# A change to a kernel

A Trainium2 kernel in raw Bass. Each change is traced through the code before it is run; then its result is given, and at the end why.

## The inputs

From the reference program:

~~~python
kernel_name = 'mk_pixart_seq_d2_seqx_r4_36a305'
~~~

The reference program's inputs, by name, type and shape:

~~~text
x: float32 [8, 256, 256]
cond_1024: float32 [8, 256]
ctx_768: float32 [8, 120, 192]
L0_xcond_ln1_w: float32 [256]
L0_xcond_ln1_b: float32 [256]
L0_xcond_g1_w: float32 [256, 256]
L0_xcond_g1_b: float32 [256]
L0_xcond_b1_w: float32 [256, 256]
L0_xcond_b1_b: float32 [256]
L0_xcond_ln2_w: float32 [256]
L0_xcond_ln2_b: float32 [256]
L0_xcond_g2_w: float32 [256, 256]
L0_xcond_g2_b: float32 [256]
L0_xcond_b2_w: float32 [256, 256]
L0_xcond_b2_b: float32 [256]
L0_xcond_sa_wq: float32 [256, 1024]
L0_xcond_sa_wkv: float32 [256, 2048]
L0_xcond_sa_wo: float32 [1024, 256]
L0_xcond_sa_bo: float32 [256]
L0_xcond_ca_lnc_w: float32 [192]
L0_xcond_ca_lnc_b: float32 [192]
L0_xcond_ca_wq: float32 [256, 1024]
L0_xcond_ca_wkv: float32 [192, 2048]
L0_xcond_ca_wo: float32 [1024, 256]
L0_xcond_ca_bo: float32 [256]
L0_xcond_ff_w1: float32 [256, 1024]
L0_xcond_ff_b1: float32 [1024]
L0_xcond_ff_w2: float32 [1024, 256]
L0_xcond_ff_b2: float32 [256]
L1_xcond_W_ada: float32 [256, 1536]
L1_xcond_b_ada: float32 [1536]
L1_xcond_W_qkv: float32 [256, 768]
L1_xcond_b_qkv: float32 [768]
L1_xcond_W_proj: float32 [256, 256]
L1_xcond_b_proj: float32 [256]
L1_xcond_W_ctx: float32 [192, 256]
L1_xcond_b_ctx: float32 [256]
L1_xcond_W_q: float32 [256, 256]
L1_xcond_W_k: float32 [256, 256]
L1_xcond_W_v: float32 [256, 256]
L1_xcond_W_out: float32 [256, 256]
L1_xcond_b_out: float32 [256]
L1_xcond_W_fc1: float32 [256, 1024]
L1_xcond_b_fc1: float32 [1024]
L1_xcond_W_fc2: float32 [1024, 256]
L1_xcond_b_fc2: float32 [256]
~~~

## The kernel

This version passes the check below. Parts that the changes do not touch are left out, as marked.

~~~python
from contextlib import ExitStack
import numpy as np
import concourse.bass as bass
from concourse import mybir
F32 = mybir.dt.float32
F16 = mybir.dt.float16
ALU = mybir.AluOpType
ACT = mybir.ActivationFunctionType
AX_X = mybir.AxisListType.X
P = 128
NB, N, D = 8, 256, 256
KD = D // P
TT = N // P
H = 16
NC, DC = 120, 192
TURNS = NB // 2
HI, LO = 0, 1
PARTS = ((HI, HI), (HI, LO), (LO, HI))
W_SCALE = 64.0
P_SCALE = 1024.0
CHUNK = 1024
COLS = {}
def _columns():
    at = 0
    for name, c in (("ln1_w", 2), ("ln1_b", 2), ("ln2_w", 2), ("ln2_b", 2), ("g1_b", 2), ("b1_b", 2),
                    ("g2_b", 2), ("b2_b", 2), ("lnc_w", 2), ("lnc_b", 2), ("ff_b1", 8), ("b_ada", 12),
                    ("b_qk", 4), ("b_ctx", 2), ("b_fc1", 8)):
        COLS[name] = at
        at += c
    return at
NCOLS = _columns()
class Stage:
    def __init__(self, nc, ctx, index, name, kind, coef, eps, DH=0, cross=False, rope=False, gelu=None, order=0):
        self.index, self.name, self.kind, self.coef, self.eps = index, name, kind, coef, eps
        self.cross, self.rope, self.gelu, self.order = cross, rope, gelu, order
        self.att = kind == "att"
        def sem(what):
            return ctx.enter_context(nc.semaphore(f"{name}_{what}"))
        if self.att:
            self.DH = DH
            self.NK = NC if cross else N
            self.KP = NC if cross else P
            self.KT = self.NK // self.KP
            self.TH = P // DH
            self.M = H * DH // P
            self.HU = 4 if cross else 2
            self.HG = 256 // DH
            self.NG = H // self.HG
            self.UI = self.HG // self.HU
            self.U = self.NG * TT * self.UI
            self.NO = self.NG * TT
            self.ahead = 4 if cross else 6
            self.NQK = self.M
            self.NV = (2 * self.KT) if DH == 64 else 1
            self.s_ready = sem("s_ready")
            self.max_ready = sem("max_ready")
            self.p_ready = sem("p_ready")
            self.pt_ready = sem("pt_ready")
            self.pt_hi = sem("pt_hi")
            self.pt_copied = sem("pt_copied")
            self.av_done = sem("av_done")
            self.rinv_ready = sem("rinv_ready")
            self.o_ready = sem("o_ready")
            self.oT_hi = sem("oT_hi")
            self.oT_done = sem("oT_done")
            self.v_hi = sem("v_hi")
            self.v_ready = sem("v_ready")
            self.vbias = DH == 16 and not cross
            if self.vbias:
                self.v_raw = sem("v_raw")
            self.qk_raw = sem("qk_raw")
            self.qk_out = sem("qk_out")
            if rope:
                self.rope_step = sem("rope_step")
            if cross:
                self.ctx_in = [sem(f"ctx_in{k}") for k in (0, 1)]
                self.chat_ready = sem("chat_ready")
                self.c_f32 = sem("c_f32")
                self.c_hi = sem("c_hi")
                self.cT_ready = sem("cT_ready")
                if rope:
                    self.ctx_stats = sem("ctx_stats")
                    self.ctx_sums = sem("ctx_sums")
                    self.ctx_veps = sem("ctx_veps")
                    self.ctx_rstd = sem("ctx_rstd")
                else:
                    self.c_raw = sem("c_raw")
        else:
            self.g_f32 = sem("g_f32")
            self.g_hi = sem("g_hi")
            self.g_ready = sem("g_ready")
    def stats(self, whose):
        return [(whose, w, 0) for w in ["LN"] + ["CN"] * self.cross]
    def norms(self):
        return [("next", w, 0) for w in ["LX"] + ["CX"] * self.cross]
    def inputs(self):
        return [("next", w, j) for w, j in [("LNT", 0)] + [("CT", 0)] * self.cross
                + [("CP", 0)] * (self.cross and not self.rope)
                + ([("QK", j) for j in range(self.NQK)] if self.att else [])]
    def values(self):
        return [("next", "V", j) for j in range(self.NV)] if self.att else []
    def at_time(self, n):
        return [(what, n - lag) for what, lag in (("S", 0), ("T", 2), ("E", 0), ("AV", 4)) if 0 <= n - lag < self.U]
    def head(self):
        return [("next",) + s for n in range(self.ahead) for s in self.at_time(n)] if self.att else []
    def first_steps(self):
        return ([("next", "W", (self, c)) for c in range(self.chunks)] + self.stats("next") + self.norms()
                + self.inputs() + self.values() + self.stats("later") + self.head())
    def steps(self, nxt, later, heavy=None):
        split = [("own", "W", (heavy, c)) for c in range(heavy.chunks)] if heavy else []
        side = nxt.inputs() if nxt else []
        norms = nxt.norms() if nxt else []
        values = nxt.values() if nxt else []
        stats = later.stats("later") if later else []
        out = []
        if not self.att:
            out = [("own", "F1", 0)] + norms + [("own", "F1", j) for j in range(1, 4)] + side
            if nxt and nxt.att:
                return out + values + nxt.head() + [("own", "WO", 0)] + stats + split
            return out + [("own", "WO", 0)] + stats + split
        follows = nxt.ahead if nxt and nxt.att else 0
        first_side = self.ahead + 1
        last_side = self.U + (1 if nxt and nxt.att and nxt.rope else -1)
        slots = max(1, min(len(side), last_side - first_side))
        first_value = first_side + slots
        value_slots = max(self.U + 3, first_value + 1) - first_value
        end = self.U + max(4, follows)
        due = []
        for n in range(end):
            both = [("own",) + s for s in self.at_time(n)]
            if 0 <= n - self.U < follows:
                both += [("next",) + s for s in nxt.at_time(n - self.U)]
            main = [s for what in ("S", "T", "E") for s in both if s[1] == what]
            products = [s for s in both if s[1] == "AV"]
            if n >= self.ahead:
                out += main
                if n == self.ahead:
                    out += norms
                if n == self.U:
                    out += stats
                if split:
                    out.append(split.pop(0))
                if first_side <= n < first_side + slots:
                    k = n - first_side
                    out += side[k * len(side) // slots:(k + 1) * len(side) // slots]
                if first_value <= n < first_value + value_slots:
                    k = n - first_value
                    out += values[k * len(values) // value_slots:(k + 1) * len(values) // value_slots]
                while due and due[0][0] <= n:
                    out.append(("own", "OT", due.pop(0)[1]))
                out += products
            if 4 <= n < self.U + 4 and (n - 4) % self.UI == self.UI - 1:
                due.append((n + 2, (n - 4) // self.UI))
        out += [("own", "OT", n) for _, n in due]
        return out + [("own", "WO", 0)] + split
JOBS = ("LNT", "CT", "CP", "QK", "V", "OT", "F1", "WO")
def count_jobs(steps):
    return sum(s[1] in JOBS for s in steps)
def build(nc, x_dram, ctx_dram, condT, cols, ropes, rows, weights, out):
    with ExitStack() as ctx:
        def sb(name, shape, dtype=F32):
            return ctx.enter_context(nc.sbuf_tensor(name, shape, dtype))
        def sem(name):
            return ctx.enter_context(nc.semaphore(name))
        stages = [
            Stage(nc, ctx, 0, "sa0", "att", 0, 1e-5, DH=64, rope=True, order=0),
            Stage(nc, ctx, 1, "ca0", "att", 0, 1e-5, DH=64, cross=True, rope=True, order=1),
            Stage(nc, ctx, 2, "ff0", "ffn", 1, 1e-5, gelu=ACT.Gelu),
            Stage(nc, ctx, 3, "sa1", "att", 2, 1e-6, DH=16, order=2),
            Stage(nc, ctx, 4, "ca1", "att", 3, 1e-6, DH=16, cross=True, order=3),
            Stage(nc, ctx, 5, "ff1", "ffn", 4, 1e-6, gelu=ACT.Gelu_apprx_tanh),
        ]
        xs = [x_dram] + [nc.dram_tensor(f"x_after_{st.name}", [NB, N, D], F32, kind="Internal").ap()
                       for st in stages[:-1]] + [out]
        coef_dram = nc.dram_tensor("coefs", [5, NB, P, 4], F32, kind="Internal").ap()
        WSIZE = 8192
        wsplit = [sb(f"wsplit{k}", [P, 2, WSIZE], F16) for k in (0, 1)]
        wload = [sb(f"wload{k}", [P, CHUNK]) for k in (0, 1)]
        chunks = []
        for st in stages:
            pieces = {}
            for src, k, n, at in weights[st.index].values():
                for kt in range(k):
                    col_, rows_ = at + kt * n, min(P, src.shape[0] - kt * P)
                    pieces.setdefault(col_ // CHUNK, []).append(
                        (col_ % CHUNK, rows_, n, src[kt * P:kt * P + rows_, :]))
            chunks.append([pieces[c] for c in sorted(pieces)])
            st.chunks = len(pieces)
        colsb = sb("colsb", [P, NCOLS])
        condsb = sb("condsb", [P, KD, NB])
# ... lines 191 to 211 left out
        cRaw = sb("cRaw", [P, 2, 2, NC], F16)
        stats = sb("stats", [P, TT, 6])
        mv = sb("mv", [P, TT, 2])
        veps = sb("veps", [P, TT])
# ... lines 216 to 236 left out
        def bank(name):
            return ctx.enter_context(nc.psum_tensor(name, [P, 512], F32))
# ... lines 239 to 256 left out
        ln_rstd = sem("ln_rstd")
        xhat_ready = sem("xhat_ready")
        xb_ready = sem("xb_ready")
        h_f32 = sem("h_f32")
# ... lines 261 to 265 left out
        blank0 = sem("blank0")
        y_ready = sem("y_ready")
        pj_ready = sem("pj_ready")
        pj_free = [sem(f"pj_free{k}") for k in (0, 1)]
        mod_w = {name: kbd[name == "W_ada"][:, :, :].rearrange("p h n -> p (h n)") for name, *_ in weights["mod"]}
        def wview(st, name):
            k, n, at = weights[st.index][name][1:4]
            return wsplit[st.index % 2][:, :, at:at + k * n].rearrange("p s (k n) -> p s k n", k=k)
        def vview(t):
            st = t.st
            return vaug[t.par][:, :, 0:st.KT * H * (st.DH + 1)].rearrange("p s (t h d) -> p s t h d", t=st.KT, h=H)
        def kview(t):
            flat = kbd[t.par][:, :, :].rearrange("p h n -> p (h n)")
            return flat[:, 0:H * t.st.NK].rearrange("p (h n) -> p h n", h=H)
        class Batch:
            def __init__(self, st, i, par):
                self.st, self.i, self.par = st, i, par
                self.B = 2 * i + par
                self.G = 2 * i + (par + NB * st.index)
                self.GP = i + TURNS * st.index
        class Jobs:
            def __init__(self, i, per_turn, at):
                self.i, self.per_turn, self.at = i, per_turn, at
            def slot(self):
                j, self.at = self.at, self.at + 1
                return j % 2, self.i * (self.per_turn // 2) + j // 2, self.i * self.per_turn + j + 1
        def chunks_before(st, c):
            return sum(len(x) for x in chunks[:st.index]) + c
        def loads_before(st, c):
            g = chunks_before(st, c)
            flat = [x for stage_chunks in chunks for x in stage_chunks]
            return sum(len(x) for x in flat[g % 2:g:2])
        def walk(eng, run, enter, begin=None):
            enter(stages[0])
            jobs = Jobs(0, 0, 0)
            run(None, Batch(stages[0], 0, 0), Batch(stages[0], 0, 1), jobs, stages[0].first_steps())
            at = jobs.at
            for s, st in enumerate(stages):
                per = count_jobs(st.steps(st, st))
                if begin:
                    begin(st)
                with eng.Fori(0, TURNS - 1) as i:
                    run(Batch(st, i, 0), Batch(st, i, 1), Batch(st, i + 1, 0), Jobs(i, 2 * per, at),
                        st.steps(st, st))
                    run(Batch(st, i, 1), Batch(st, i + 1, 0), Batch(st, i + 1, 1), Jobs(i, 2 * per, at + per),
                        st.steps(st, st))
                at += (NB - 2) * per
                i = TURNS - 1
                nxt = stages[s + 1] if s + 1 < len(stages) else None
                first, second = (Batch(nxt, 0, 0), Batch(nxt, 0, 1)) if nxt else (None, None)
                run(Batch(st, i, 0), Batch(st, i, 1), first, Jobs(0, 0, at), st.steps(st, nxt, nxt))
                at += per
                if nxt:
                    enter(nxt)
                run(Batch(st, i, 1), first, second, Jobs(0, 0, at), st.steps(nxt, nxt))
                at += count_jobs(st.steps(nxt, nxt))
        block = ctx.enter_context(nc.Block())
        @block.sync
        def _(sp):
            sp.dma_start(colsb[:, :], cols).then_inc(param_in, 16)
            sp.dma_start(condsb[:, :, :], condT).then_inc(param_in, 16)
            sp.dma_start(ropesb[:, :, :], ropes).then_inc(param_in, 16)
            sp.dma_start(rowsb[:, :, :], rows.partition_broadcast(P)).then_inc(param_in, 16)
            for name, k, n, at, src in weights["mod"]:
                sp.dma_start(mod_w[name][:, at:at + k * n].rearrange("p (k n) -> p k n", k=k),
                             src.rearrange("(k p) n -> p k n", p=P)).then_inc(mod_w_in, 16)
            def load_x(t, b):
                st = t.st
                if not (st.index == 0 and b is t.par):
                    sp.wait_ge(xhat_ready, t.G - 1)
                    sp.wait_ge(xb_ready, t.G - 1)
                    sp.wait_ge(h_ready, t.G - 1)
                if st.index:
                    sp.wait_ge(stored[t.par], 16 * (t.GP - TURNS + 1) + 1)
                sp.dma_start(xt[t.par][:, :, :], xs[st.index][b].rearrange("(t p) d -> p t d", p=P))\
                    .then_inc(x_in[t.par], 16)
                sp.dma_start(coef[t.par][:, :], coef_dram[st.coef, b]).then_inc(x_in[t.par], 16)
                if st.cross:
                    if b is not t.par:
                        sp.wait_ge(st.chat_ready, t.B - 1)
                    sp.dma_start(ctxt[t.par][0:NC, :], ctx_dram[b]).then_inc(st.ctx_in[t.par], 16)
            def store_y(t, b):
                sp.wait_ge(y_ready, t.G + 1)
                sp.dma_start(xs[t.st.index + 1][b].rearrange("(t p) d -> p t d", p=P), yt[t.par][:, :, :])\
                    .then_inc(stored[t.par], 16)
            for par in (0, 1):
                sp.sem_inc(stored[par], 1)
            sp.wait_ge(coef_ready, 1)
# ... lines 354 to 357 left out
            for s, st in enumerate(stages):
                nxt = stages[s + 1] if s + 1 < len(stages) else None
                with sp.Fori(0, TURNS - 1) as i:
                    for par in (0, 1):
# ... lines 362 to 370 left out
        def _(pool):
# ... lines 372 to 378 left out
            g.memset(epsb[:, 1, :], stages[3].eps)
            g.memset(halfpow[:, :], -0.5).then_inc(ident_step, 1)
            pool.wait_ge(ident_step, 3)
            g.affine_select(out=ident[:, :], in_=ident[:, :], compare_op=ALU.not_equal, fill=1.0, base=0,
                            pattern=[[-1, P]], channel_multiplier=1).then_inc(ident_step, 1)
            g.affine_select(out=headmask[:, :], in_=headmask[:, :], compare_op=ALU.is_ge, fill=0.0, base=0,
                            pattern=[[-16, 8]], channel_multiplier=1).then_inc(ident_step, 1)
            pool.wait_ge(ident_step, 5)
            g.affine_select(out=headmask[:, :], in_=headmask[:, :], compare_op=ALU.is_ge, fill=0.0, base=15,
                            pattern=[[16, 8]], channel_multiplier=-1).then_inc(ident_step, 1)
            pool.wait_ge(ident_step, 6)
            def blank(st, par):
                t = Batch(st, 0, par)
                g.memset(kbd[par][:, :, :], 0.0)
                for kt in range(st.KT):
                    g.memset(vview(t)[:, HI, kt, :, st.DH], 1.0)
                    last = g.memset(vview(t)[:, LO, kt, :, st.DH], 0.0)
                last.then_inc(kv_blank, 1)
                pool.wait_ge(kv_blank, 2 * st.order + par + 1)
            def enter(st):
                if st.att:
                    if st.index:
                        pool.wait_ge(y_ready, NB * st.index - 1)
                    else:
                        pool.wait_ge(mod_mm, 1)
                    blank(st, 0)
                    if st.index == 0:
                        blank(st, 1)
            def norm_rstd(t):
                pool.wait_ge(ln_sums, t.G + 1)
                g.tensor_tensor(veps[:, :], mv[:, :, 1], epsb[:, t.st.index // 3, :], ALU.add)\
                    .then_inc(ln_veps, 1)
                pool.wait_ge(ln_veps, t.G + 1)
                g.tensor_tensor(rstd[:, :], veps[:, :], halfpow[:, :], ALU.pow).then_inc(ln_rstd, 1)
            def add_bias(t):
                pool.wait_ge(x_in[t.par], 32 * (t.GP + 1))
                pool.wait_ge(xhat_ready, t.G + 1)
                g.tensor_tensor(xb[t.par][:, :, :], xt[t.par][:, :, :],
                                rowsb[:, t.st.index, :].unsqueeze(1).to_broadcast([P, TT, D]), ALU.add)\
                    .then_inc(xb_ready, 1)
            def ctx_norm_rstd(t):
                st = t.st
                pool.wait_ge(st.ctx_sums, t.B + 1)
                g.tensor_tensor(cveps[0:NC, :], cmv[0:NC, 1:2], epsb[0:NC, 0, 0:1], ALU.add)\
                    .then_inc(st.ctx_veps, 1)
                pool.wait_ge(st.ctx_veps, t.B + 1)
                g.tensor_tensor(crstd[0:NC, :], cveps[0:NC, :], halfpow[0:NC, 0:1], ALU.pow)\
                    .then_inc(st.ctx_rstd, 1)
            def finish_qk(t, j):
                st, B = t.st, t.B
                kv = kview(t)
                if st.rope:
                    isk = j % 2
                    cols_ = st.NK if isk else N
                    m = 2 * (j // 2)
                    view = lambda buf: buf[:, 0:2 * cols_].rearrange("p (m n) -> p m n", m=2)
                    pool.wait_ge(st.qk_raw, B * st.NQK + j + 1)
                    sin = ropesb[:, 3 if isk else 1, 0:cols_].unsqueeze(1).to_broadcast([P, 2, cols_])
                    g.tensor_tensor(view(sh[j % 2]), view(sh[j % 2]), sin, ALU.mult).then_inc(st.rope_step, 1)
                    pool.wait_ge(st.rope_step, B * st.NQK + j + 1)
                    if not isk:
                        g.tensor_tensor(qT[t.par][:, m:m + 2, :], view(t1[j % 2]), view(sh[j % 2]), ALU.add)\
                            .then_inc(st.qk_out, 1)
                    else:
                        for hh in (0, 1):
                            r = slice(64 * hh, 64 * hh + 64)
                            dst = kv[r, 2 * m + hh:2 * m + 4:2, :]
                            last = g.tensor_tensor(dst, view(t1[j % 2])[r], view(sh[j % 2])[r], ALU.add)
                        last.then_inc(st.qk_out, 1)
                        pool.wait_ge(st.qk_out, B * st.NQK + j + 1)
                elif j == 1:
                    pool.wait_ge(st.qk_raw, B * 2 + 2)
                    for m in (0, 1):
                        last = g.tensor_tensor(
                            kv[:, 8 * m:8 * m + 8, :],
                            ksb[:, m, 0:st.NK].unsqueeze(1).to_broadcast([P, 8, st.NK]),
                            headmask[:, :].unsqueeze(2).to_broadcast([P, 8, st.NK]), ALU.mult)
                    last.then_inc(st.qk_out, 1)
            def run(own, nxt, later, jobs, steps):
                for whose, what, j in steps:
                    t = {"own": own, "next": nxt, "later": later}[whose]
                    if what == "LN":
                        norm_rstd(t)
                    elif what == "CN" and t.st.rope:
                        ctx_norm_rstd(t)
                    elif what == "LX":
                        add_bias(t)
                    elif what == "QK":
                        finish_qk(nxt, j)
            def begin(st):
                if st.att and st.index:
                    pool.wait_ge(y_ready, NB * st.index)
                    blank(st, 1)
            walk(pool, run, enter, begin)
        @block.scalar
        def _(act):
            a = nc.scalar
            def load_chunk(st, c):
                for col_, rows_, n, src in chunks[st.index][c]:
                    act.dma_start(wload[chunks_before(st, c) % 2][0:rows_, col_:col_ + n], src)\
                        .then_inc(w_in[chunks_before(st, c) % 2], 16)
            def begin(st):
                if st.index + 1 < len(stages):
                    nxt = stages[st.index + 1]
                    act.wait_ge(w_ready, chunks_before(nxt, 0))
                    for c in range(2):
                        load_chunk(nxt, c)
            act.wait_ge(blank0, 1)
            for c in range(2):
                load_chunk(stages[0], c)
            act.wait_ge(param_in, 64)
            a.activation(esb[:, :, :], condsb[:, :, :], ACT.Exp, scale=-1.0).then_inc(silu_step, 1)
            a.activation(bq4[:, :], colsb[:, COLS["b_qk"]:COLS["b_qk"] + 2], ACT.Copy, scale=0.25)\
                .then_inc(silu_step, 1)
            act.wait_ge(silu_step, 2)
            def col(name, c, rows_=P):
                return colsb[0:rows_, COLS[name] + c:COLS[name] + c + 1]
            def run(own, nxt, later, jobs, steps):
                    for whose, what, j in steps:
                        t = {"own": own, "next": nxt, "later": later}[whose]
                        st, B = t.st, t.B
                        follows = whose == "next" and own is not None and own.st.att
                        if what in JOBS:
                            k, before, count = jobs.slot()
                            ps = ps_j[k]
                            pv = ps[:, :].rearrange("p (m n) -> p m n", m=2)
                        if what == "W":
                            ws, c = j
                            at = chunks_before(ws, c)
                            if 1 <= c < ws.chunks - 1:
                                act.wait_ge(w_ready, at)
                                load_chunk(ws, c + 1)
                            act.wait_ge(w_in[at % 2], 16 * (loads_before(ws, c) + len(chunks[ws.index][c])))
                            a.activation(wsplit[ws.index % 2][:, HI, c * CHUNK:(c + 1) * CHUNK],
                                         wload[at % 2][:, :], ACT.Copy, scale=W_SCALE).then_inc(w_hi, 1)
                        elif what == "LNT":
                            act.wait_ge(pj_ready, count)
                            act.wait_ge(x_in[t.par], 32 * (t.GP + 1))
                            c = coef[t.par]
                            a.activation(h32[:, 0, :], pv[:, 0, :], ACT.Identity, scale=c[:, 0:1], bias=c[:, 2:3])
                            a.activation(h32[:, 1, :], pv[:, 1, :], ACT.Identity, scale=c[:, 1:2], bias=c[:, 3:4])\
                                .then_inc(h_f32, 1)
                            act.wait_ge(h_f32, t.G + 1)
                            act.sem_inc(pj_free[k], 1)
                            a.activation(hT[:, HI], h32[:, :, :], ACT.Copy).then_inc(h_hi, 1)
                        elif what in ("CT", "CP"):
                            act.wait_ge(pj_ready, count)
                            per = 1 if st.rope else 2
                            nth = B * per + (what == "CP") + 1
                            rows_ = P if what == "CP" else DC - P
                            for m, r in ((0, P), (1, rows_)):
                                src = ps[0:r, m * NC:(m + 1) * NC]
                                if what == "CP":
                                    last = a.activation(c32[0:r, m, :], src, ACT.Identity, scale=1 / W_SCALE,
                                                        bias=col("b_ctx", m))
                                elif st.rope:
                                    last = a.activation(c32[0:r, m, :], src, ACT.Identity,
                                                        scale=col("lnc_w", m, r), bias=col("lnc_b", m, r))
                                else:
                                    last = a.activation(c32[0:r, m, :], src, ACT.Copy)
                            last.then_inc(st.c_f32, 1)
                            act.wait_ge(st.c_f32, nth)
                            act.sem_inc(pj_free[k], 1)
                            dst = cT if what == "CP" or st.rope else cRaw
                            a.activation(dst[:, HI, 0, :], c32[:, 0, :], ACT.Copy)
                            a.activation(dst[0:rows_, HI, 1, :], c32[0:rows_, 1, :], ACT.Copy).then_inc(st.c_hi, 1)
                        elif what == "QK" and not st.rope:
                            act.wait_ge(pj_ready, count)
                            for m in (0, 1):
                                if j == 0:
                                    last = a.activation(qT[t.par][:, m, :], pv[:, m, :], ACT.Identity, scale=0.25 / W_SCALE,
                                                        bias=0.0 if st.cross else bq4[:, m:m + 1])
                                else:
                                    if m == 0 and not (isinstance(B, int) and B == 0):
                                        act.wait_ge(st.qk_out, B)
                                    last = a.activation(ksb[:, m, 0:st.NK], ps[:, m * st.NK:(m + 1) * st.NK],
                                                        ACT.Identity, scale=1 / W_SCALE,
                                                        bias=0.0 if st.cross else col("b_qk", 2 + m))
                            last.then_inc(st.qk_raw, 1)
                            act.wait_ge(st.qk_raw, B * 2 + j + 1)
# ... lines 559 to 572 left out
                        elif what == "E":
# ... lines 574 to 576 left out
                            elif follows:
                                act.wait_ge(own.st.pt_ready, (own.B + 1) * own.st.U + j - 1)
                            for hh in range(st.HU):
                                c = slice(hh * st.NK, (hh + 1) * st.NK)
                                last = a.activation(prob[j % 2][:, c], ps_s[j % 2][:, c], ACT.Exp,
                                                    bias=negmax[j % 2][:, hh:hh + 1])
                            last.then_inc(st.p_ready, 1)
                        elif what == "T":
# ... lines 585 to 587 left out
                            elif follows:
                                act.wait_ge(own.st.av_done, (own.B + 1) * own.st.U + j - 3)
                            a.activation(probT[j % 4][0:st.KP, HI, :], ps_t[j % 2][0:st.KP, :], ACT.Copy,
                                         scale=P_SCALE).then_inc(st.pt_hi, 1)
                        elif what == "OT":
                            act.wait_ge(pj_ready, count)
                            g_, tt = j // TT, j % TT
                            a.activation(oT[:, HI, 2 * g_:2 * g_ + 2, tt * P:tt * P + P],
                                         ps[:, 0:256].rearrange("p (f n) -> p f n", f=2), ACT.Copy)\
                                .then_inc(st.oT_hi, 1)
                        elif what == "F1":
                            act.wait_ge(pj_ready, count)
                            if j >= 2:
                                act.wait_ge(st.g_ready, B * 4 + j - 1)
                            name = "ff_b1" if st.index == 2 else "b_fc1"
                            for m in (0, 1):
                                last = a.activation(t1[j % 2][:, m * N:(m + 1) * N], pv[:, m, :], st.gelu,
                                                    scale=1 / W_SCALE, bias=col(name, 2 * j + m))
                            last.then_inc(st.g_f32, 1)
                            act.wait_ge(st.g_f32, B * 4 + j + 1)
                            act.sem_inc(pj_free[k], 1)
                            a.activation(oT[:, HI, 2 * j:2 * j + 2, :],
                                         t1[j % 2][:, :].rearrange("p (m n) -> p m n", m=2), ACT.Copy)\
                                .then_inc(st.g_hi, 1)
            walk(act, run, lambda st: None, begin)
        @block.vector
        def _(dve):
            v = nc.vector
            dve.wait_ge(silu_step, 2)
            v.tensor_scalar(esb[:, :, :], esb[:, :, :], 1.0, None, ALU.add).then_inc(mod_step, 1)
            dve.wait_ge(mod_step, 1)
            v.reciprocal(esb[:, :, :], esb[:, :, :]).then_inc(mod_step, 1)
# ... lines 620 to 629 left out
            for s in range(5):
                for k in range(KD):
                    if s < 2:
                        w = colsb[:, COLS[("ln1_w", "ln2_w")[s]] + k:COLS[("ln1_w", "ln2_w")[s]] + k + 1]
                        b_ = colsb[:, COLS[("ln1_b", "ln2_b")[s]] + k:COLS[("ln1_b", "ln2_b")[s]] + k + 1]
                        gain, shift = modsb[:, 4 * s + k, :], modsb[:, 4 * s + 2 + k, :]
                        v.tensor_scalar(coefsb[:, s, :, k], gain, w, None, ALU.mult)
                        last = v.scalar_tensor_tensor(coefsb[:, s, :, 2 + k], gain, b_, shift, ALU.mult, ALU.add)
                    else:
# ... lines 639 to 644 left out
            def norm(t):
                xs_ = xt[t.par]
                dve.wait_ge(x_in[t.par], 32 * (t.GP + 1))
                for tt in range(TT):
                    last = v.bn_stats(stats[:, tt, :], xs_[:, tt, :])
                last.then_inc(ln_stats, 1)
                dve.wait_ge(ln_stats, t.G + 1)
                v.memset(tick[:, :], 0.0)
                for tt in range(TT):
                    last = v.bn_aggr(mv[:, tt, :], stats[:, tt, :])
                last.then_inc(ln_sums, 1)
            def normalise(t):
                xs_ = xt[t.par]
                dve.wait_ge(ln_rstd, t.G + 1)
                if not (isinstance(t.G, int) and t.G == 0):
                    dve.wait_ge(h_ready, t.G)
                for tt in range(TT):
                    last = v.tensor_scalar(xhat[:, tt, :], xs_[:, tt, :], mv[:, tt, 0:1],
                                           rstd[:, tt:tt + 1], ALU.subtract, ALU.mult)
                last.then_inc(xhat_ready, 1)
            def norm_ctx(t):
                st = t.st
                rows_ = ctxt[t.par][0:NC, :]
                dve.wait_ge(st.ctx_in[t.par], 16 * (t.i + 1))
                if st.rope:
                    v.bn_stats(cstats[0:NC, :], rows_).then_inc(st.ctx_stats, 1)
                    dve.wait_ge(st.ctx_stats, t.B + 1)
                    v.memset(tick[:, :], 0.0)
                    v.bn_aggr(cmv[0:NC, :], cstats[0:NC, :]).then_inc(st.ctx_sums, 1)
            def normalise_ctx(t):
                st = t.st
                rows_ = ctxt[t.par][0:NC, :]
                if st.rope:
                    dve.wait_ge(st.ctx_rstd, t.B + 1)
                    v.tensor_scalar(chat[0:NC, :], rows_, cmv[0:NC, 0:1], crstd[0:NC, 0:1],
                                    ALU.subtract, ALU.mult).then_inc(st.chat_ready, 1)
                else:
                    v.tensor_copy(chat[0:NC, :], rows_).then_inc(st.chat_ready, 1)
            def run(own, nxt, later, jobs, steps):
                    for whose, what, j in steps:
                        t = {"own": own, "next": nxt, "later": later}[whose]
                        st, B = t.st, t.B
                        follows = whose == "next" and own is not None and own.st.att
                        if what in JOBS:
                            k, before, count = jobs.slot()
                            ps = ps_j[k]
                        if what == "W":
# ... lines 692 to 695 left out
                            v.scalar_tensor_tensor(dst[:, LO], wload[at % 2][:, :], W_SCALE, dst[:, HI],
                                                   ALU.mult, ALU.subtract).then_inc(w_ready, 1)
                        elif what == "LNT":
                            dve.wait_ge(h_hi, t.G + 1)
                            v.tensor_tensor(hT[:, LO], h32[:, :, :], hT[:, HI], ALU.subtract)\
                                .then_inc(h_ready, 1)
                        elif what in ("CT", "CP"):
                            per = 1 if st.rope else 2
                            dve.wait_ge(st.c_hi, B * per + (what == "CP") + 1)
                            dst, done = (cT, st.cT_ready) if what == "CP" or st.rope else (cRaw, st.c_raw)
                            rows_ = P if what == "CP" else DC - P
# ... lines 707 to 730 left out
                        elif what == "QK" and st.rope:
# ... lines 732 to 734 left out
                            if j >= 2 or not (isinstance(B, int) and B == 0):
                                dve.wait_ge(st.qk_out, B * st.NQK + j - 1)
                            cos = ropesb[:, 2 if isk else 0, 0:n].unsqueeze(1).to_broadcast([P, 2, n])
                            v.tensor_tensor(t1[j % 2][:, 0:2 * n].rearrange("p (m n) -> p m n", m=2),
                                            ps[:, 0:2 * n].rearrange("p (m n) -> p m n", m=2), cos, ALU.mult)
                            v.stream_shuffle(sh[j % 2][:, 0:2 * n], ps[:, 0:2 * n], [c ^ 1 for c in range(32)])\
                                .then_inc(st.qk_raw, 1)
                            dve.wait_ge(st.qk_raw, B * st.NQK + j + 1)
                            dve.sem_inc(pj_free[k], 1)
                        elif what == "V":
# ... lines 745 to 765 left out
                        elif what == "S":
# ... lines 767 to 769 left out
                            elif follows:
                                dve.wait_ge(own.st.p_ready, (own.B + 1) * own.st.U + j - 1)
                            v.tensor_reduce(negmax[j % 2][:, 0:st.HU],
                                            ps_s[j % 2][:, 0:st.HU * st.NK].rearrange("p (h n) -> p h n", h=st.HU),
# ... lines 774 to 792 left out
                        elif what == "WO":
# ... lines 794 to 797 left out
                            v.scalar_tensor_tensor(yt[t.par][:, :, :], ps[:, :].rearrange("p (t d) -> p t d", t=TT),
                                                   1 / W_SCALE, xb[t.par][:, :, :], ALU.mult, ALU.add)\
                                .then_inc(y_ready, 1)
                            dve.wait_ge(y_ready, t.G + 1)
                            dve.sem_inc(pj_free[k], 1)
            walk(dve, run, lambda st: None)
        @block.tensor
        def _(pe):
# ... lines 806 to 823 left out
            def enter(st):
                if st.index:
                    pe.wait_ge(w_ready, chunks_before(st, st.chunks))
            def project(ps_out, lhsT, rhs, rows_):
                todo = [(k, r, a_, b_) for k, r in enumerate(rows_) for a_, b_ in PARTS]
                for n, (k, r, a_, b_) in enumerate(todo):
                    last = te.matmul(ps_out, lhsT(a_, k, r), rhs(b_, k, r), start=(n == 0),
                                     stop=(n == len(todo) - 1))
                return last
            def run(own, nxt, later, jobs, steps):
                    for whose, what, j in steps:
                        t = {"own": own, "next": nxt, "later": later}[whose]
# ... lines 836 to 842 left out
                        if what == "LNT" and st.index == 0 and own is None:
                            pe.wait_ge(w_ready, chunks_before(st, st.chunks))
                        if what == "LNT":
                            pe.wait_ge(xhat_ready, t.G + 1)
                            for f in range(KD):
                                for tt in range(TT):
# ... lines 849 to 890 left out
                        elif what == "S":
                            if j % (TT * st.UI) == 0:
                                if st.rope:
                                    pe.wait_ge(st.qk_out, B * st.NQK + 2 * (j // (TT * st.UI)) + 2)
                                else:
                                    pe.wait_ge(st.qk_raw, (B + 1) * 2)
# ... lines 897 to 899 left out
                            elif follows:
                                pe.wait_ge(own.st.p_ready, (own.B + 1) * own.st.U + j - 1)
                            grp, rest = j // (TT * st.UI), j % (TT * st.UI)
                            tt, h0 = rest // st.UI, grp * st.HG + (rest % st.UI) * st.HU
# ... lines 904 to 911 left out
                        elif what == "T":
# ... lines 913 to 915 left out
                            elif follows:
                                pe.wait_ge(own.st.pt_copied, (own.B + 1) * own.st.U + j - 1)
                            for blk in range(4):
                                last = te.transpose(ps_t[j % 2][0:st.KP, blk * P:(blk + 1) * P],
                                                    prob[j % 2][:, blk * st.KP:(blk + 1) * st.KP], ident[:, :])
                            last.then_inc(st.pt_ready, 1)
                        elif what == "AV":
# ... lines 923 to 929 left out
                            if j % st.UI == 0:
                                if n >= 2:
                                    pe.wait_ge(st.o_ready, B * st.NO + n - 1)
                                elif follows:
                                    pe.wait_ge(own.st.o_ready, (own.B + 1) * own.st.NO + n - 1)
                            grp, rest = j // (TT * st.UI), j % (TT * st.UI)
                            w = st.DH + 1
# ... lines 937 to 976 left out
def kernel(**inputs):
# ... lines 978 to 982 left out
    def dram(name, a):
        a = np.ascontiguousarray(a)
        arrays[name] = a
        return nc.dram_tensor(name, a.shape, _mybir.dt.from_np(a.dtype), kind="ExternalInput").ap()
    L0, L1 = "L0_xcond_", "L1_xcond_"
    g = {k: np.asarray(v) for k, v in inputs.items()}
    def columns(v):
        v = np.concatenate([v, np.zeros((-len(v)) % P, v.dtype)])
        return v.reshape(-1, P).T
# ... lines 992 to 1007 left out
    def w(name):
        return dram("in_" + name, g[name])
    def place(*items):
        out, at = {}, 0
        for name, src, n in items:
            k = -(-src.shape[0] // P)
            out[name] = (src, k, n, at)
            at += k * n
        return out
# ... lines 1017 to 1029 left out
    mod, at = [], 0
# ... lines 1031 to 1037 left out
    out = nc.dram_tensor("out_0", [NB, N, D], _mybir.dt.float32, kind="ExternalOutput").ap()
# ... lines 1039 to 1042 left out
~~~

## The check

Each version is built for the chip and then run in the instruction-level simulator with its race detector on. The run must end, and the outputs must be finite and agree with the reference within bounds. A version can fail by a data race, a semaphore race, a deadlock, NaN or inf, wrong values, a read of memory that it has not written, or a refusal by the build. The simulator fills memory that was never written with NaN and refuses most reads of bytes that still belong to an earlier tile.

## Change 1, to the kernel above

~~~diff
--- before.py
+++ after.py
@@ -91,12 +91,15 @@
             self.g_ready = sem("g_ready")
     def stats(self, whose):
         return [(whose, w, 0) for w in ["LN"] + ["CN"] * self.cross]
-    def norms(self):
-        return [("next", w, 0) for w in ["LX"] + ["CX"] * self.cross]
-    def inputs(self):
-        return [("next", w, j) for w, j in [("LNT", 0)] + [("CT", 0)] * self.cross
-                + [("CP", 0)] * (self.cross and not self.rope)
-                + ([("QK", j) for j in range(self.NQK)] if self.att else [])]
+    def norms(self, whose):
+        return [(whose, w, 0) for w in ["LX"] + ["CX"] * self.cross]
+    def turned(self, whose):
+        return [(whose, w, 0) for w in ["LNT"] + ["CT"] * self.cross]
+    def queries_keys(self):
+        qk = [("next", "QK", j) for j in range(self.NQK)] if self.att else []
+        if self.cross and not self.rope:
+            qk.insert(1, ("next", "CP", 0))
+        return qk
     def values(self):
         return [("next", "V", j) for j in range(self.NV)] if self.att else []
     def at_time(self, n):
@@ -104,26 +107,30 @@
     def head(self):
         return [("next",) + s for n in range(self.ahead) for s in self.at_time(n)] if self.att else []
     def first_steps(self):
-        return ([("next", "W", (self, c)) for c in range(self.chunks)] + self.stats("next") + self.norms()
-                + self.inputs() + self.values() + self.stats("later") + self.head())
+        return ([("next", "W", (self, c)) for c in range(self.chunks)] + self.stats("next")
+                + self.norms("next") + [("next", "XB", 0)] + self.turned("next") + self.queries_keys()
+                + self.values() + self.stats("later") + self.head())
     def steps(self, nxt, later, heavy=None):
         split = [("own", "W", (heavy, c)) for c in range(heavy.chunks)] if heavy else []
-        side = nxt.inputs() if nxt else []
-        norms = nxt.norms() if nxt else []
+        norms = nxt.norms("next") if nxt and not (nxt is self and self.cross) else []
+        side = (nxt.turned("next") if norms else []) + nxt.queries_keys() if nxt else []
+        early = later is not None and later is nxt and later.cross
+        bias = [("next", "XB", 0)] if nxt else []
         values = nxt.values() if nxt else []
         stats = later.stats("later") if later else []
         out = []
         if not self.att:
-            out = [("own", "F1", 0)] + norms + [("own", "F1", j) for j in range(1, 4)] + side
+            out = [("own", "F1", 0)] + norms + bias + [("own", "F1", j) for j in range(1, 4)] + side
             if nxt and nxt.att:
                 return out + values + nxt.head() + [("own", "WO", 0)] + stats + split
             return out + [("own", "WO", 0)] + stats + split
         follows = nxt.ahead if nxt and nxt.att else 0
-        first_side = self.ahead + 1
+        first_side = self.ahead + (1 if norms else 0)
         last_side = self.U + (1 if nxt and nxt.att and nxt.rope else -1)
         slots = max(1, min(len(side), last_side - first_side))
         first_value = first_side + slots
         value_slots = max(self.U + 3, first_value + 1) - first_value
+        assert first_value + value_slots <= self.U + 4
         end = self.U + max(4, follows)
         due = []
         for n in range(end):
@@ -135,9 +142,11 @@
             if n >= self.ahead:
                 out += main
                 if n == self.ahead:
-                    out += norms
+                    out += norms + bias
                 if n == self.U:
                     out += stats
+                if n == end - 2 and early:
+                    out += later.norms("later")
                 if split:
                     out.append(split.pop(0))
                 if first_side <= n < first_side + slots:
@@ -149,6 +158,8 @@
                 while due and due[0][0] <= n:
                     out.append(("own", "OT", due.pop(0)[1]))
                 out += products
+                if n == end - 1 and early:
+                    out += later.turned("later")
             if 4 <= n < self.U + 4 and (n - 4) % self.UI == self.UI - 1:
                 due.append((n + 2, (n - 4) // self.UI))
         out += [("own", "OT", n) for _, n in due]
@@ -412,7 +423,10 @@
                 g.tensor_tensor(rstd[:, :], veps[:, :], halfpow[:, :], ALU.pow).then_inc(ln_rstd, 1)
             def add_bias(t):
                 pool.wait_ge(x_in[t.par], 32 * (t.GP + 1))
-                pool.wait_ge(xhat_ready, t.G + 1)
+                if t.st.cross:
+                    pool.wait_ge(y_ready, t.G - 1)
+                else:
+                    pool.wait_ge(xhat_ready, t.G + 1)
                 g.tensor_tensor(xb[t.par][:, :, :], xt[t.par][:, :, :],
                                 rowsb[:, t.st.index, :].unsqueeze(1).to_broadcast([P, TT, D]), ALU.add)\
                     .then_inc(xb_ready, 1)
@@ -461,7 +475,7 @@
                         norm_rstd(t)
                     elif what == "CN" and t.st.rope:
                         ctx_norm_rstd(t)
-                    elif what == "LX":
+                    elif what == "XB":
                         add_bias(t)
                     elif what == "QK":
                         finish_qk(nxt, j)
~~~

### Trace

1. Hunks, in the diff's order.
 - `norms(whose)` takes the target batch.
 - `turned(whose)` holds LNT, plus CT for a cross stage.
 - `queries_keys()` holds the QK jobs, with CP inserted at position 1 where the stage is cross without rope.
 - `first_steps` gains an `XB` step.
 - `steps`: `norms` becomes empty when `nxt is self and self.cross`, and `side` then has no `turned`. `early` is set when `later is nxt and later.cross`. `bias` is the XB step. `first_side` shifts, and an assert is added.
 - Slot loop: `norms + bias` at `n == self.ahead`, `later.norms("later")` at `end - 2`, and `later.turned("later")` after the products at `end - 1`.
 - `add_bias`: a cross stage waits `y_ready, t.G - 1` instead of `xhat_ready, t.G + 1`.
 - GpSimd `run`: `add_bias` hangs on XB.
 - Touched: xhat, chat, hT, h32, cT, cRaw, xb, both `ps_j` banks, `pj_ready`, `pj_free`, `xhat_ready`, `y_ready`, `xb_ready`. `walk` is not in the diff.

2. Does the assert refuse the build? For ca0, HU=4, HG=4, NG=4, UI=1, so U=4·2·1=8 and ahead=4. In the loop `norms` is empty, so first_side=4 and last_side=8+1=9. Side is 4 QK, so slots=4, first_value=8 and value_slots=11-8=3. The sum 11 ≤ 12 holds. For sa0, HU=2, HG=4, UI=2, U=16 and ahead=6. With nxt=ca0 the side is LNT, CT and 4 QK, so 6; first_side=7, last_side=17, slots=6, first_value=13, value_slots=6, and 19 ≤ 20. For ca1, DH=16 gives HG=16, NG=1, UI=4, U=8. Its side is QK0, CP, QK1, so 3; first_side=4, last_side=7, slots=3, first_value=7, value_slots=4, and 11 ≤ 12. Value slots end at U+3 unless first_value reaches U+3. The largest first_value is first_side + slots, at most U+1 or U-1 here, so the assert closes.

3. Is hT overwritten while QK still reads it? In ca0, end=8+max(4,4)=12. Values occupy n=8..10 and `turned("later")` comes at n=11, after them. TensorE reaches the LNT matmuls after QK and V. The Trainium skill states that matmuls complete in program order, and ScalarE writes h32 and hT only after `act.wait_ge(pj_ready, count)` for that LNT. With a correct count, that wait closes the hazard. cT is covered likewise, since K and V precede the CT job.

4. Does every cross batch get its norms and turn exactly once? The last sa0 run is `st.steps(nxt, nxt)` with nxt=ca0. Its `norms` serve batch 0 and `early` serves batch 1. Loop runs with own=0..5 serve batches 2..7 through `later`. The run `st.steps(st, nxt, nxt)` has own=6 and next=7; `norms` is empty and `early` is false because later is ff0 while nxt is ca0. Batch 7 was served by own=5. The coverage is complete, once each.

5. Is the new `add_bias` ordering sound? Reads of xt wait on `x_in`. Overwriting xb[par] for batch G needs WO of G-2 finished; `y_ready >= G-1` means exactly that. `load_x` still waits for both `xhat_ready` and `xb_ready` at G-1 before replacing that parity's xt. Closed.

6. Are mv and rstd reused too early? LN(later) at n=U in turn b concerns batch b+2, and its normalise follows at end-2=10 of that same turn. The next LN is in turn b+1. `normalise` waits `ln_rstd, t.G + 1` and `h_ready, t.G`; LNT of the preceding batch came at the end of the earlier turn, or in sa0's side slots. No cycle appears.

7. Do the job numbers still match the jobs emitted? LNT and CT are in `JOBS`. `walk` sets `per = count_jobs(st.steps(st, st))`. For ca0 that list has 4 QK, NV=2·1=2 V, NO=4·2=8 OT, 1 WO, and through `early` LNT and CT: per=17.
 The three loop trips use `Jobs(i, 34, at)` and `Jobs(i, 34, at + 17)`. They emit 17 each, so `at += (NB - 2) * per` adds 102 correctly.

8. The next run is `st.steps(st, nxt, nxt)`, with self=nxt=ca0 and later=ff0. By step 4 neither `norms` nor `early` supplies LNT and CT. It emits 4+2+8+1=15 jobs. Then `at += per` adds 17.
 Was this equal before the change? Yes: the old `side = nxt.inputs()` had LNT and CT whenever nxt was self, whatever `later` was, so both forms emitted 17. The change breaks this equality. The entering run is counted by `at += count_jobs(st.steps(nxt, nxt))`, which includes sa0's two extra jobs, so it does not compensate.

9. Numbers from there: let X be the jobs emitted by the end of ca0's batch 6. The next run starts with at=X+2. Its first job takes j=X+2 and count=X+3, while it is really job X+1. Bank parity is unchanged, because the surplus is 2. Consumers wait `pj_ready, count`, two above the value their own job supplies.
 Could TensorE run two jobs ahead to satisfy it? Its `pj_ready` increment and `pj_free` waits are left out (partly left out: run). With `before` also raised by one, a wait on it would stop TensorE itself. That exact stopping place is not needed for the result.

10. The tail settles it even if TensorE ran ahead freely. The surplus persists through ff0 and sa1, whose per-run counts agree. ca1 again has LNT and CT in `steps(st, st)` but not in `steps(st, nxt, nxt)`, making the surplus 4. In ff1's final run the job list is F1 ×4 and WO. F1 j=3 is the penultimate job. If T jobs exist, its own number is T-1, but it waits `pj_ready >= T-1+4 = T+3`. One increment per job yields at most T. That ScalarE wait can never be met. ca0's end is the likelier earlier stop, through the same mismatch.

11. Does another failure come first? CX writes chat at n=10, after DVE passed the preceding CT through `c_hi`, which follows the PE product. ca1's cRaw is read by CP before the later CT at the turn's end. No new operand type or memory is introduced; XB is the same GpSimd SBUF add. No earlier fault stands out.

12. Ranking: the job-count mismatch in `walk` is certain on every schedule and leaves waits above any attainable `pj_ready` value. The new data orderings in steps 3, 5 and 6 close. The forecast is a hang beginning after ca0's penultimate batch, when jobs for its last batch carry numbers two too high.

Verdict before the run: it deadlocks (chance of passing: 3 in 100).

### Result

The version deadlocked.

~~~text
DeadlockException: Deadlock detected!
simulate(): machine quiescent with 10 timeline(s) still parked — deadlock:
  Core 0: ACT waits for PE, PE waits for ACT.
  The program has branches, so an instruction said to be still to come may never run.
  Core 0: ACT is stuck at I-2843 (EventSemaphore, just before kernel.py:532): pj_ready (Sem214) is 335 and must be >= 338. PE I-12319 (Matmult, kernel.py:863) would add 1, but comes 4 instructions after I-12315, where PE is stuck; 120 more instructions would add to it.
  Core 0: PE is stuck at I-12315 (EventSemaphore, just before kernel.py:863): pj_free1 (Sem216) is 168 and must be >= 169. ACT I-2847 (EventSemaphore, just before kernel.py:537) would add 1, but comes 3 instructions after I-2843, where ACT is stuck; 60 more instructions would add to it.
  Core 0: PL is stuck at I-1203 (TensorTensor, kernel.py:420): ln_sums (Sem200) is 17 and must be >= 18. DVE I-6754 (BNStatsAggregate, kernel.py:668) would add 1, but comes 24 instructions after I-6713, where DVE is stuck; 14 more instructions would add to it.
  Core 0: SP is stuck at I-249 (DMACopy, kernel.py:360): y_ready (Sem213) is 15 and must be >= 16. DVE I-6804 (TensorScalarPtr, kernel.py:812) wou
~~~

## Trying a fix

Steps 7 to 9 found it. `pj_ready` is 335 and ScalarE wants 338: two too many for job 336, the `LNT` opening ca0's last run. `at += per` must count the list actually run; the loop's and entering run's counts already match theirs.

~~~diff
--- before.py
+++ after.py
@@ -326,5 +326,5 @@
                 first, second = (Batch(nxt, 0, 0), Batch(nxt, 0, 1)) if nxt else (None, None)
                 run(Batch(st, i, 0), Batch(st, i, 1), first, Jobs(0, 0, at), st.steps(st, nxt, nxt))
-                at += per
+                at += count_jobs(st.steps(st, nxt, nxt))
                 if nxt:
                     enter(nxt)
~~~

Every engine takes its numbers from `walk`, so ca0's last run now starts at 335 and its first job waits for 336. ca1 is mended by the same line, and other stages keep their counts. The risk is a hazard the hang hid: the moved `LNT`, `CT` and normalising steps meet waits in left-out lines, and ca1 never ran. The printed waits order the overwrites of `xt`, `xb`, `hT`, `chat` and `cRaw`, so passing is likely. Chance of passing: 86 in 100.

The patched version passed the check.

The pass confirms that ca0's and ca1's boundary counts now match, and that the moved steps hold together in the simulator, though several waits among them are left out; the patched version was not run on a chip. The patch cures the fault and gives up nothing of the change. The forecast's "Every engine takes its numbers from `walk`" is false: the sync engine does not call `walk`, and GpSimd's `run` ignores `jobs`.

## Why change 1 failed

The rule comes from the code: `at` has to equal the number of jobs emitted, since `slot()` derives `before` and `count` from it. In the first passing kernel `at += per` was harmless because `side = nxt.inputs()` always carried LNT, and CT for a cross stage, whatever `later` was.

A chip would hang too: the Trainium skill's page on debugging hangs names unsatisfiable semaphore waits as a usual cause (not run).

The trace in hindsight. The forecast was right. Step 8 decided it: the run toward ff0 has two jobs fewer than `per`.

Step 2, "4 QK" for ca0 and in sa0's side: NQK = 16·64/128 = 8. For ca0 slots=5, first_value=9, value_slots=2; for sa0 toward ca0 side=10, slots=10, first_value=17, value_slots=2. Sums 11 and 19 stand.

Step 3, "Values occupy n=8..10": 9..10.

Step 7, "4 QK", "per=17", "Jobs(i, 34, at)", "Jobs(i, 34, at + 17)", "They emit 17 each", "adds 102": 8 QK, 21, 42, 21, 21, 126.

Step 8, "4+2+8+1=15 jobs", "adds 17", "both forms emitted 17": 8+2+8+1=19, 21, 21. The gap of two stands.

Step 9 left TensorE's stopping place open, as its lines are left out; the message settles that TensorE did stop.

To carry over. When a change makes a step list depend on which stage or batch follows, recount the jobs of every call in `walk` and compare each with what advances the shared counter there, above all at the stage boundary.
